# A change to a kernel

A Trainium2 kernel in raw Bass. Each change is traced through the code before it is run; then its result is given, and at the end why.

## The inputs

From the reference program:

~~~python
kernel_name = 'mk_gps_d2_gnn_r16_a26f34'
~~~

The reference program's inputs, by name, type and shape:

~~~text
x: float32 [3125, 256]
src: int32 [100000]
dst: int32 [100000]
edge_weight: float32 [100000]
L0_gnn_W_self: float32 [256, 256]
L0_gnn_W_neighbor: float32 [256, 256]
L0_gnn_bias: float32 [256]
L0_mix_W_qkv: float32 [256, 768]
L0_mix_b_qkv: float32 [768]
L0_mix_W_out: float32 [256, 256]
L0_mix_b_out: float32 [256]
L0_ffn_W1: float32 [256, 1024]
L0_ffn_b1: float32 [1024]
L0_ffn_Wg: float32 [1024, 8]
L0_ffn_bg: float32 [8]
L0_ffn_Wd: float32 [8, 1024, 256]
L0_ffn_bd: float32 [8, 256]
L1_gnn_weight: float32 [256, 256]
L1_gnn_bias: float32 [256]
L1_mix_Wq: float32 [256, 256]
L1_mix_bq: float32 [256]
L1_mix_Wk: float32 [256, 256]
L1_mix_bk: float32 [256]
L1_mix_Wv: float32 [256, 256]
L1_mix_bv: float32 [256]
L1_mix_Wo: float32 [256, 256]
L1_mix_bo: float32 [256]
L1_mix_W1: float32 [256, 1024]
L1_mix_b1: float32 [1024]
L1_mix_W2: float32 [1024, 256]
L1_mix_b2: float32 [256]
L1_mix_ln1_g: float32 [256]
L1_mix_ln1_b: float32 [256]
L1_mix_ln2_g: float32 [256]
L1_mix_ln2_b: float32 [256]
L1_ffn_Wg: float32 [256, 8]
L1_ffn_bg: float32 [8]
L1_ffn_W1: float32 [8, 256, 512]
L1_ffn_b1: float32 [8, 512]
L1_ffn_W2: float32 [8, 512, 256]
L1_ffn_b2: float32 [8, 256]
~~~

## The kernel

This version passes the check below. Parts that the changes do not touch are left out, as marked.

~~~python
import math
from contextlib import ExitStack
import concourse.bass as bass
from concourse import mybir
F32 = mybir.dt.float32
BF16 = mybir.dt.bfloat16
I32 = mybir.dt.int32
ALU = mybir.AluOpType
ACT = mybir.ActivationFunctionType
AX = mybir.AxisListType
N, E, D = 3125, 100000, 256
B = 125
NB = N // B
KC = D // 128
ET = 128
# ... lines 16 to 26 stand in the diff
FF = 1024
JF = FF // 128
# ... lines 29 to 31 left out
NS = NB // G
HALVES = ((0, 3 * B), (3 * B, G * B))
PT = 2 * B
MAXP = -(-N // PT)
CAP = N + PT
ALLP = 2 * N // PT + E0
DT = 20
AA, AB = 2, 4
# ... lines 40 to 43 left out
ds = bass.ds
def take(eng, sem, n=1):
    eng.wait_ge(sem, n)
    eng.sem_clear(sem)
class Chain:
    def __init__(self, eng, sem):
        self.eng, self.sem, self.n = eng, sem, 0
# ... lines 51 to 54 left out
    def restart(self):
        if self.n:
            self.eng.sem_clear(self.sem)
        self.n = 0
def program(nc, a, out):
    ctx = ExitStack()
    with ctx:
        def sb(name, shape, dt=F32):
            return ctx.enter_context(nc.sbuf_tensor(name, shape, dt))
        def sem(name):
            return ctx.enter_context(nc.semaphore(name))
        def pair(name):
            return [sem(name + "0"), sem(name + "1")]
        banks = [ctx.enter_context(nc.psum_tensor(f"bank{i}", [128, 512], F32)) for i in range(8)]
        ps_agg, ps_kv = banks[0], banks[7]
        ps_t, ps_h, ps_y = banks[1:3], banks[3:5], banks[5:7]
        feat0 = nc.dram_tensor("feat0", (N + 1, D), F32).ap()
        feat1 = nc.dram_tensor("feat1", (N + 1, D), F32).ap()
        rows_a = nc.dram_tensor("rows_a", (N, 2 * D), F32).ap()
        rows_b = nc.dram_tensor("rows_b", (N, 3 * D), F32).ap()
        agg_rows0 = nc.dram_tensor("agg_rows0", (N, D), F32).ap()
        agg_rows1 = nc.dram_tensor("agg_rows1", (N, D + 1), F32).ap()
        rows_x = nc.dram_tensor("rows_x", (N, D), F32).ap()
# ... lines 78 to 84 left out
        iota = sb("iota", [ET, B])
        base = sb("base", [ET, NB])
# ... lines 87 to 95 left out
        dst_f = sb("dst_f", [ET, NTP])
        w_f = sb("w_f", [ET, NTP])
        src_i = sb("src_i", [ET, NTP], I32)
        lo_tab = sb("lo_tab", [1, NB], I32)
        tail_n = sb("tail_n", [1, NB], I32)
        cum_tab = sb("cum_tab", [1, NB + 1], I32)
        cum_f = sb("cum_f", [1, NB + 1])
# ... lines 103 to 110 stand in the diff
        oh = sb("oh", [ET, CH + 1, B])
        inv_out = sb("inv_out", [B, NB])
# ... lines 113 to 152 left out
        arena = sb("arena", [128, 19020])
        def cut(at, n, parts=B):
            return arena[0:parts, at:at + n]
        row_a = cut(0, 2560).rearrange("p (i n) -> p i n", i=G)
        row_b = cut(2560, 3840).rearrange("p (i n) -> p i n", i=G)
        x1, y, f_out = (cut(n, 1280).rearrange("p (i n) -> p i n", i=G) for n in (6400, 7680, 8960))
        x_in = cut(8960, PT // B * D).rearrange("p (i n) -> p i n", i=2)
        y_out = cut(8960 + PT // B * D, PT // B * D).rearrange("p (i n) -> p i n", i=2)
        t4 = cut(10240, 2500, 128).rearrange("p (k n) -> p k n", k=4)
        ht = cut(12740, 5000, 128).rearrange("p (j n) -> p j n", j=8)
        ek = cut(12740, 2560).rearrange("p (i n) -> p i n", i=G)
        v1 = cut(15300, G * 258).rearrange("p (i c n) -> p i c n", i=G, c=2)
        t4f = cut(12740, 512, 128)
        bv_rows = cut(13252, 250, 128).rearrange("p (c n) -> p c n", c=2)
        sums = [(x1, y, row_a[:, :, 0:D], f_out),
                tuple(xg[0:B, G * k:G * k + G, 0:D] for k in range(4))]
        x_big = cut(0, 6400).rearrange("p (b d) -> p b d", b=NB)
# ... lines 170 to 172 left out
        kvf = cut(17740, 512, 128)
# ... lines 174 to 183 left out
        def scratch(rows, at, n):
            return xg[0:rows, at:at + n, :].rearrange("p a b -> p (a b)")
        e_i32 = [scratch(TR, 4 * i, 4)[:, 0:TC * ET].bitcast(I32) for i in range(2)]
# ... lines 187 to 197 stand in the diff
            sem(n) for n in ("x_loaded", "edges_loaded", "w_mix0_loaded", "w_hid0_loaded", "w_layer1_loaded",
                             "w_c_loaded", "biases_c_loaded", "b1_loaded"))
        const_full, edge_f_full, edge_ps_full, edge_ps_free = (
            sem(n) for n in ("consts_made", "edges_as_float", "edge_turn_full", "edge_turn_free"))
# ... lines 202 to 210 stand in the diff
            sem(n) for n in ("gather_buffer_clear", "w_prep", "w_prep_ps", "w_prep2", "setup_done"))
# ... lines 212 to 221 stand in the diff
        h_act, h_dve, h_free = pair("hidden_ps_full"), pair("proj_ps_full"), pair("hidden_ps_free")
        y_dve, y_free = pair("y_ps_full"), pair("y_ps_free")
# ... lines 224 to 250 left out
        dve_s, act_s = sem("vector_steps"), sem("scalar_steps")
# ... lines 252 to 266 left out
        block = ctx.enter_context(nc.Block())
        @block.sync
        def _(sp):
# ... lines 270 to 272 left out
            def sorted_rows(layer):
                sp.wait_ge(routes_full, layer + 1)
                for e in range(E0):
                    tail = sp.value_load(tail_tab[0:1, e:e + 1], min_val=CAP * e, max_val=CAP * e + N)
                    sp.dma_start(sorted_in[ds(tail, PT), :].rearrange("(i p) d -> p i d", p=B),
                                 zeros[:, :].unsqueeze(1).to_broadcast([B, PT // B, D])).then_inc(tails_stored, 16)
# ... lines 279 to 291 left out
            sp.wait_ge(edge_pad, 1)
            for e_r, n in zip(e_rows, ("dst", "src", "edge_weight")):
                sp.dma_start(e_r[TRF:TRF + 1, :], a[n][TRF * row_n:(TRF + 1) * row_n].unsqueeze(0)).then_inc(l_edge, 16)
                sp.dma_start(e_r[TRF + 1:TR, 0:E - (TRF + 1) * row_n],
                             a[n][(TRF + 1) * row_n:E].unsqueeze(0)).then_inc(l_edge, 16)
# ... lines 297 to 321 left out
            sp.dma_start(lo_tab[:, :], block_lo.rearrange("b o -> o b")).then_inc(blk_loaded, 16)
            sp.dma_start(tail_n[:, :], block_n.rearrange("b o -> o b")).then_inc(blk_loaded, 16)
# ... lines 324 to 342 left out
            for g in range(ALLP // 3):
                sp.dma_start(ov[g], zeros[:, :].unsqueeze(1).to_broadcast([B, 6, D])).then_inc(out_filled, 16)
# ... lines 345 to 420 left out
        def _(pool):
# ... lines 422 to 424 left out
            pool.memset(e_i32[1][TRF:TR, rest], NO_SRC)
            chain(pool.memset(e_f32[2][TRF:TR, rest], 0.0))
            pool.sem_inc(edge_pad, 1)
# ... lines 428 to 432 left out
            pool.iota(next_col[:, :], [[1, 1]], base=1, channel_multiplier=1, allow_small_or_imprecise_dtypes=True)
            pool.iota(region[:, :], [[CAP, E0]], base=0, channel_multiplier=0, allow_small_or_imprecise_dtypes=True)
            pool.iota(pair_at[:, :], [[PT, MAXP]], base=0, channel_multiplier=0, allow_small_or_imprecise_dtypes=True)
            chain(pool.affine_select(out=ident[:, :], in_=ident[:, :], compare_op=ALU.not_equal, fill=1.0,
                                     base=0, pattern=[[-1, 128]], channel_multiplier=1))
            pool.iota(iota[:, :], [[1, B]], base=0, channel_multiplier=0, allow_small_or_imprecise_dtypes=True)
            pool.iota(base[:, :], [[B, NB]], base=0, channel_multiplier=0, allow_small_or_imprecise_dtypes=True)
            chain(pool.iota(base_col[:, :], [[1, 1]], base=0, channel_multiplier=B, allow_small_or_imprecise_dtypes=True))
            pool.memset(dst_f[:, NT:], float(NO_DST))
            pool.memset(w_f[:, NT:], 0.0)
            chain(pool.memset(src_i[:, NT:], NO_SRC))
            chain.restart()
            pool.sem_inc(const_full, 1)
            pool.dma_start(sorted_in[0:1, :], zeros[0:1, :]).then_inc(scattered, 16)
            for f in (feat0, feat1):
                pool.dma_start(f[N:N + 1, :], zeros[0:1, :]).then_inc(pads_stored, 16)
            take(pool, scratch_free)
            pool.iota(t_iot, [[1, NT]], base=0, channel_multiplier=0,
# ... lines 451 to 453 left out
            chain.restart()
# ... lines 455 to 485 stand in the diff
                full = w_full[e % 2]
# ... lines 487 to 493 left out
            def scatter(n, src):
                take(pool, pos_full)
                for k in range(n):
                    for i in range(G):
                        pool.indirect_dma_start(
                            sorted_in, bass.IndirectOffsetOnAxis(ap=pos_cur[:, k, i:i + 1], axis=0),
                            src[:, i, :], None).then_inc(scattered, 16)
            def collect(s, j, dsts):
                take(pool, got_used[j])
                n = len(dsts)
                chain(pool.tensor_copy(pos_get[j][:, 0:n, :], pos_tab[:, 0:n, ds(s * G, G)]))
                chain.restart()
                for k, dst in enumerate(dsts):
                    for i in range(G):
# ... lines 508 to 514 stand in the diff
                expert_w(0, e)
            for b in range(AA * NS, NB):
                gather(0, b, feat0)
                if b >= AA * NS + AB and (b - AA * NS) % AB == 0:
# ... lines 519 to 529 left out
            with pool.Fori(1, NS) as s:
# ... lines 531 to 545 left out
            with pool.Fori(0, NS // 2) as p:
# ... lines 547 to 549 left out
        @block.tensor
        def _(pe):
            def mm(o, w, r, first, last, check=True):
                return pe.matmul(o, w, r, start=first, stop=last, skip_group_check=not check)
            def zero(ps, cols, start, stop):
                return mm(ps[:, 0:cols], zero_w[:, :], zero_r[:, 0:cols], start, stop, False)
            def turn(ps, at, src, n=B):
                return pe.transpose(ps[:, at:at + n], src, ident[0:n, 0:n])
            def turn_rows(*srcs):
                for i in range(G):
                    take(pe, t_free[i % 2])
# ... lines 561 to 567 left out
                    pe.sem_clear(t_full)
# ... lines 569 to 575 stand in the diff
                if g >= 2:
                    pe.wait_ge(edge_ps_free, g - 1)
                ps = ps_h[g % 2]
                for c in range(4):
                    last = pe.transpose(ps[0:ET, TR * c:TR * c + TR],
                                        e_f32[g // 2][:, ET * (4 * (g % 2) + c):ET * (4 * (g % 2) + c + 1)],
# ... lines 582 to 590 left out
            for r in range(KC):
                for c in range(KC):
                    mm(ps_y[1][:, D * r:D * r + D], t4f[:, 128 * (KC * r + c):128 * (KC * r + c) + 128],
                       wo[:, c, :], c == 0, c == KC - 1)
            for c in range(KC):
                last = mm(ps_t[0][0:B, 0:D], bv_rows[:, c, :], wo[:, c, :], c == 0, c == KC - 1)
            last.then_inc(w_prep_ps, 1)
            take(pe, setup_done)
            def aggregate(b, cols, layer, before):
                first = pe.value_load(cum_tab[0:1, ds(b, 1)], min_val=0, max_val=MAXT * NB)
                n = pe.value_load(tail_n[0:1, ds(b, 1)], min_val=1, max_val=MAXT)
                landed = (b + layer * NB + 1) * (16 * GS)
                landed = landed if isinstance(landed, int) else pe.snap(landed)
                take(pe, agg_free)
                for k in range(GR):
                    take(pe, oh_full[k])
# ... lines 607 to 627 stand in the diff
                    for half, (lo, hi) in enumerate(HALVES):
                        take(pe, h_free[half])
                        for c in range(KC):
                            last = mm(ps_h[half][:, 0:hi - lo], w[:, c, 128 * j:128 * j + 128], t4[:, c, lo:hi],
                                      c == 0, c == KC - 1)
                        last.then_inc(h_act[half], 1)
            def gates(lhs, n):
                take(pe, t_free[0])
                for i in range(G):
                    for j in range(n):
                        last = mm(ps_t[0][0:B, 8 * i:8 * i + 8], lhs(j, i), wg[:, j, :], j == 0, j == n - 1)
                last.then_inc(ps_full, 1)
            def ranks():
                take(pe, v_full)
                take(pe, t_free[0])
                for i in range(G):
                    o = ps_t[0][0:B, E0 * i:E0 * i + E0]
                    mm(o, upper[:, :], gate[:, i, :], True, i == 0)
                    for j in range(i):
                        mm(o, ones[0:B, :], gate[:, j, :], False, j == i - 1)
                for i in range(G):
                    last = mm(ps_t[0][0:B, E0 * G:E0 * G + E0], ones[0:B, :], gate[:, i, :], i == 0, i == G - 1)
                last.then_inc(ps_full, 1)
            def experts(layer, w1, w2, n):
                def turn_pair():
                    take(pe, xin_full, 16)
                    take(pe, t_free[0])
# ... lines 655 to 711 left out
            zero(ps_kv, 512, False, True).then_inc(sums_full, 1)
# ... lines 713 to 779 left out
            zero(ps_kv, NB, False, True).then_inc(deg_ps_full, 1)
# ... lines 781 to 784 left out
            zero(ps_kv, 258, False, True).then_inc(sums_full, 1)
# ... lines 786 to 853 left out
        def _(act):
            chain = Chain(act, act_s)
            def copy_turned(n):
                for i in range(G):
# ... lines 858 to 860 left out
                    act.sem_inc(t_free[i % 2], 1)
# ... lines 862 to 869 left out
            def units(slot, n, b, func):
                for j in range(n):
                    for half, (lo, hi) in enumerate(HALVES):
                        take(act, h_act[half])
                        last = act.activation(ht[:, slot + j, lo:hi], ps_h[half][:, 0:hi - lo], func, bias=b(j))
                        if j < n - 1 or half == 0:
                            last.then_inc(h_free[half], 1)
                chain(last)
                act.sem_inc(h_free[1], 1)
                act.sem_inc(ht_full[slot // 4], 1)
                chain.restart()
            def keep_aggregate(b, ap):
                cols = ap.shape[1]
# ... lines 883 to 885 left out
                act.sem_inc(agg_free, 1)
                act.dma_start(ap[ds(b * B, B), :], agg_t[:, 0:cols]).then_inc(aggt_free, 16)
# ... lines 888 to 892 left out
            def experts(layer, n, b):
                def copy_pair():
# ... lines 895 to 898 left out
                    act.sem_inc(t_free[0], 1)
# ... lines 900 to 904 left out
                for e in range(E0):
                    trips = act.value_load(pair_tab[0:1, e:e + 1], min_val=1, max_val=MAXP)
                    first = act.value_load(before_tab[0:1, e:e + 1], min_val=e, max_val=ALLP - E0 + e)
                    with act.Fori(0, trips) as t:
                        for j in range(n):
                            take(act, h_act[j % 2])
                            last = act.activation(ht[:, j, 0:PT], ps_h[j % 2][:, 0:PT], ACT.Gelu, bias=b(e, j))
                            if j < n - 1:
                                last.then_inc(h_free[j % 2], 1)
                        chain(last)
                        act.sem_inc(ht_full[0], 1)
                        act.sem_inc(h_free[(n - 1) % 2], 1)
                        copy_pair()
                        take(act, yout_full)
                        pair = nc.s_assert_within(act.snap(first + t), 0, ALLP - 1,
                                                  skip_runtime_bounds_check_because="ALLP pairs hold all rows")
# ... lines 921 to 1022 left out
        def _(dve):
            chain = Chain(dve, dve_s)
            ts, tt, stt = dve.tensor_scalar, dve.tensor_tensor, dve.scalar_tensor_tensor
# ... lines 1026 to 1114 left out
            chain.restart()
# ... lines 1116 to 1118 left out
            chain(dve.tensor_copy(n_f[:, :], tail_n[:, :]))
            chain(dve.tensor_tensor_scan(cum_f[:, 1:NB + 1], ones[0:1, 0:NB], n_f[:, :], 0.0, ALU.mult, ALU.add))
# ... lines 1121 to 1126 left out
            chain(ts(st4, st4, 1.0 / D, None, ALU.mult))
            chain(tt(wq4, wq4, st4.unsqueeze(3).to_broadcast([128, KC, 2, D]), ALU.subtract))
            bq2 = bias0[:, 0:512].rearrange("p (h n) -> p h n", h=2)
            chain(dve.tensor_reduce(st[:, 0, 0:2], bq2, AX.X, ALU.add))
            chain(ts(st[:, 0, 0:2], st[:, 0, 0:2], 1.0 / D, None, ALU.mult))
            chain(tt(bq2, bq2, st[:, 0, 0:2].unsqueeze(2).to_broadcast([B, 2, D]), ALU.subtract))
            take(dve, w_prep_ps)
            for c in range(KC):
                ts(bv_rows[:, c, :], ones[:, :], b1_col[:, c:c + 1], None, ALU.mult)
# ... lines 1136 to 1142 left out
            chain.restart()
            chain(dve.memset(st2[:, :], 0.0))
# ... lines 1145 to 1183 stand in the diff
                chain(dve.tensor_reduce(st[:, 1, :], src, AX.X, ALU.max))
                chain(tt(mask, src, wide(st[:, 1, :]), ALU.is_ge))
                chain(stt(out=mask, in0=mask, scalar=-8.0, in1=iota[0:B, 0:8].unsqueeze(1).to_broadcast([B, G, 8]),
                          op0=ALU.mult, op1=ALU.add))
                chain(dve.tensor_reduce(st[:, 2, :], mask, AX.X, ALU.min))
                chain(tt(mask, mask, wide(st[:, 2, :]), ALU.is_equal))
# ... lines 1190 to 1196 stand in the diff
                    take(dve, y_dve[i % 2])
                    if i == 0:
# ... lines 1199 to 1201 left out
                    if i < G - 1:
                        last.then_inc(y_free[i % 2], 1)
                chain(last)
# ... lines 1205 to 1211 stand in the diff
                chain(tt(st[:, 8, :], st[:, 6, :], st[:, 3, :], ALU.mult))
                chain(ts(st[:, 9, :], st[:, 8, :], 1e-12, None, ALU.max))
                chain(dve.reciprocal(st[:, 10, :], st[:, 9, :]))
                chain(tt(st[:, 11, :], st[:, 10, :], st[:, 6, :], ALU.mult))
                for i in range(G):
                    last = ts(ek[:, i, 0:D], row_b[:, i, D:2 * D], st[:, 7, i:i + 1], None, ALU.mult)
# ... lines 1218 to 1220 left out
                for i in range(G):
                    last = ts(row_a[:, i, D:2 * D], row_b[:, i, 0:D], st[:, 11, i:i + 1], None, ALU.mult)
                chain(last)
                dve.sem_inc(rowa_full, 1)
                take(dve, ps_full)
                chain(tt(st2[:, 0:2], st2[:, 0:2], ps_t[0][:, 0:2], ALU.add))
# ... lines 1227 to 1234 stand in the diff
            chain(ts(st2[:, 0:2], st2[:, 0:2], 1e-12, None, ALU.max))
            chain(dve.reciprocal(st2[:, 0:2], st2[:, 0:2]))
            for c in range(KC):
                last = ts(kvf[:, D * c:D * c + D], ps_kv[:, D * c:D * c + D], st2[:, c:c + 1], 1.0 / math.sqrt(N),
                          ALU.mult, ALU.mult)
# ... lines 1240 to 1243 left out
            dve.sem_inc(y_free[0], 1)
# ... lines 1245 to 1247 left out
            dve.sem_inc(y_free[1], 1)
# ... lines 1249 to 1252 left out
            big = 12582912.0
            chain(dve.tensor_copy(src_lo, src_i[:, 0:ND]))
# ... lines 1255 to 1269 stand in the diff
                pr = ps_t[0][0:B, 0:E0 * G].rearrange("p (i e) -> p i e", i=G)
                chain(tt(lg[:, :, :], pr, cnt[:, :].unsqueeze(1).to_broadcast([B, G, E0]), ALU.add))
                chain(tt(cnt[:, :], cnt[:, :], ps_t[0][0:B, E0 * G:E0 * G + E0], ALU.add))
                dve.sem_inc(t_free[0], 1)
                for k, mask in enumerate(masks):
                    chain(tt(mask, mask, lg[:, :, :], ALU.mult))
# ... lines 1276 to 1278 left out
                chain(dve.tensor_copy(pos_f[:, 0:n, ds(s * G, G)], st[:, 4:4 + n, :]))
                dve.sem_inc(pos_full, 1)
            def routes(n):
                chain(dve.tensor_copy(tail_tab[:, :], cnt[0:1, :]))
                chain(tt(count[:, :], cnt[:, :], region[:, :], ALU.subtract))
                chain(ts(count[:, :], count[:, :], -1.0, None, ALU.add))
                chain(tt(pair_msk[:, :, :], count[:, :].unsqueeze(2).to_broadcast([B, E0, MAXP]),
                         pair_at[:, :].unsqueeze(1).to_broadcast([B, E0, MAXP]), ALU.is_ge))
                chain(dve.tensor_reduce(pairs_f[:, :], pair_msk[:, :, :], AX.X, ALU.add))
                chain(ts(pairs_f[:, :], pairs_f[:, :], 1.0, None, ALU.max))
                chain(dve.tensor_copy(pair_tab[:, :], pairs_f[0:1, :]))
                chain(dve.memset(before_f[:, :], 0.0))
                chain(dve.tensor_tensor_scan(before_f[:, 1:E0 + 1], ones[0:B, 0:E0], pairs_f[:, :], 0.0,
                                             ALU.mult, ALU.add))
# ... lines 1293 to 1295 left out
                chain(ts(shift[:, 1:E0], pairs_f[:, 0:E0 - 1], float(PT), -float(CAP), ALU.mult, ALU.add))
                for e in range(1, E0):
                    chain(ts(pos_up[:, 0:n, :], pos_f[:, 0:n, :], region[:, e:e + 1], None, ALU.is_ge))
                    chain(ts(pos_up[:, 0:n, :], pos_up[:, 0:n, :], shift[:, e:e + 1], None, ALU.mult))
# ... lines 1300 to 1304 left out
            def experts(layer):
                for e in range(E0):
                    trips = dve.value_load(pair_tab[0:1, e:e + 1], min_val=1, max_val=MAXP)
                    dve.wait_ge(w_full[e % 2], loads(layer, e))
                    chain.restart()
                    with dve.Fori(0, trips):
                        take(dve, yout_free, 16)
                        for i in range(2):
                            take(dve, y_dve[i])
                            last = tt(y_out[:, i, :], ps_y[i][0:B, 0:D], be[:, e % 2, :], ALU.add)
                            if i == 0:
                                last.then_inc(y_free[0], 1)
                        chain(last)
                        dve.sem_inc(y_free[1], 1)
                        dve.sem_inc(yout_full, 1)
                        chain.restart()
                    dve.sem_inc(w_free[e % 2], 1)
                take(dve, yout_free, 16)
                dve.sem_inc(yout_free, 16)
                dve.sem_inc(sorted_done, 1)
# ... lines 1325 to 1340 stand in the diff
                take(dve, rowx_free, 16)
                each(lambda i: tt(x1[:, i, :], ps_y[i % 2][0:B, 0:D], row_a[:, i, 0:D], ALU.add), y_dve, y_free)
# ... lines 1343 to 1358 stand in the diff
                dve.sem_inc(t_free[0], 1)
                chain(dve.tensor_reduce(st[:, 1, :], lg[:, :, :], AX.X, ALU.max))
                chain(tt(lt[:, :, :], lg[:, :, :], wide(st[:, 1, :]), ALU.subtract))
# ... lines 1362 to 1365 left out
                chain(tt(lt[:, :, :], lt[:, :, :], wide(st[:, 3, :]), ALU.mult))
                first_max(lt[:, :, :], gate[:, :, :])
                dve.sem_inc(v_full, 1)
                chain(tt(lu[:, :, :], lt[:, :, :], gate[:, :, :], ALU.mult))
                chain(dve.tensor_reduce(st[:, 0, :], lu[:, :, :], AX.X, ALU.add))
                chain(dve.tensor_copy(p_tab[:, ds(s * G, G)], st[:, 0, :]))
                chain(dve.tensor_copy(lu[:, :, :], gate[:, :, :]))
# ... lines 1373 to 1379 stand in the diff
                if not isinstance(s, int):
                    landed = dve.snap(landed)
                take(dve, rowx_in, 16)
                take(dve, rowb_free, 16)
                chain(dve.tensor_copy(p_cur[:, :], p_tab[:, ds(s * G, G)]))
                dve.wait_ge(got[0], landed)
                for i in range(G):
                    last = stt(out=row_b[:, i, 0:D], in0=y[:, i, :], scalar=p_cur[:, i:i + 1], in1=x1[:, i, :],
                               op0=ALU.mult, op1=ALU.add)
# ... lines 1389 to 1396 left out
            def messages1(s):
                take(dve, fout_ok)
                iv = inv_out[:, ds(s * G, G)].unsqueeze(2).to_broadcast([B, G, D])
                chain(tt(f_out, row_b[:, :, D:2 * D], iv, ALU.mult))
                dve.sem_inc(fout_full, 1)
            def project1(s, more):
                take(dve, k4_used)
                dve.memset(v1[:, :, :, 128:129], 1.0)
                for i in range(G):
                    take(dve, h_dve[i % 2])
                    tt(row_a[:, i, :], ps_h[i % 2][0:B, :], bias1[:, 0:512], ALU.add).then_inc(h_free[i % 2], 1)
# ... lines 1408 to 1410 left out
                    if i < G - 1:
                        last.then_inc(y_free[i % 2], 1)
                chain(last)
                dve.sem_inc(y_free[0], 1)
                for n in (1, 0):
                    chain(ts(ek[:, :, D * n:D * n + D], row_a[:, :, D * n:D * n + D], 0.0, None, ALU.min))
                    dve.sem_inc(act_in2[n], 1)
                if more:
# ... lines 1419 to 1423 left out
                if more:
# ... lines 1425 to 1428 left out
                          op0=ALU.max, op1=ALU.add))
                dve.sem_inc(q_full, 1)
# ... lines 1431 to 1437 stand in the diff
            layer0(NS - 1, 0)
            take(dve, deg_ps_full)
            chain(ts(inv_out[:, :], ps_kv[0:B, 0:NB], 1.0, None, ALU.max))
# ... lines 1441 to 1448 left out
            chain.restart()
            with dve.Fori(0, NS - 1) as s:
# ... lines 1451 to 1463 left out
            for h in range(4):
                p = slice(DH * h, DH * h + DH)
                kv = ps_kv[p, 0:258].rearrange("p (c n) -> p c n", c=KC)
                dve.tensor_copy(kvd[p, :, DH * h:DH * h + DH], kv[:, :, DH * h:DH * h + DH])
                last = dve.tensor_copy(kvd[p, :, 128 + h:129 + h], kv[:, :, 128:129])
            chain(last)
            chain.restart()
# ... lines 1471 to 1484 stand in the diff
                    take(dve, h_dve[i % 2])
                    num = ps_h[i % 2][0:B, 0:264].rearrange("p (c n) -> p c n", c=KC)
                    chain(ts(lt[:, i, :].rearrange("p (c h) -> p c h", c=KC), num[:, :, 128:132], 1e-6, None, ALU.add))
                    chain(dve.reciprocal(lt[:, i, :], lt[:, i, :]))
                    for c in range(KC):
                        last = tt(y[:, i, 128 * c:128 * c + 128].rearrange("p (h n) -> p h n", h=4),
                                  num[:, c, 0:128].rearrange("p (h n) -> p h n", h=4),
                                  lt[:, i, 4 * c:4 * c + 4].unsqueeze(2).to_broadcast([B, 4, DH]), ALU.mult)
                    if i < G - 1:
                        last.then_inc(h_free[i % 2], 1)
# ... lines 1495 to 1520 stand in the diff
                chain(dve.reciprocal(rs[:, :], sd[:, :]))
                for i in range(G):
                    last = ts(agg_s[:, i, 0:D], agg_s[:, i, 0:D], rs[:, i:i + 1], None, ALU.mult)
                chain(last)
                dve.sem_inc(v_full, 1)
                each(lambda i: tt(row_a[:, i, 0:D], ps_y[i % 2][0:B, 0:D], bc[:, 0, :], ALU.add), y_dve, y_free)
                landed = s * (32 * G) + 16 * (NB + 1)
# ... lines 1528 to 1536 stand in the diff
                chain(stt(out=f_out, in0=row_a[:, :, 0:D], scalar=-1.0, in1=f_out, op0=ALU.add, op1=ALU.add))
                dve.sem_inc(fout_full, 1)
# ... lines 1539 to 1547 stand in the diff
                dve.sem_inc(t_free[0], 1)
                first_max(lg[:, :, :], lt[:, :, :])
                chain(stt(out=lg[:, :, :], in0=lt[:, :, :], scalar=-3.0e38, in1=lg[:, :, :], op0=ALU.mult, op1=ALU.add))
                first_max(lg[:, :, :], lu[:, :, :])
# ... lines 1552 to 1561 stand in the diff
            with dve.Fori(0, NS - 2) as p:
# ... lines 1563 to 1570 left out
            def sum_step(p, j, first, last):
# ... lines 1572 to 1576 left out
                dve.wait_ge(got[j], landed if isinstance(p, int) else dve.snap(landed))
# ... lines 1578 to 1582 left out
                chain.restart()
            for j in range(2):
                sum_step(0, j, True, False)
            with dve.Fori(1, NS // 2) as p:
# ... lines 1587 to 1589 left out
_NAMES = """x src dst edge_weight L0_gnn_W_self L0_gnn_W_neighbor L0_gnn_bias L0_mix_W_qkv L0_mix_b_qkv
# ... lines 1591 to 1608 left out
~~~

## The check

Each version is built for the chip and then run in the instruction-level simulator with its race detector on. The run must end, and the outputs must be finite and agree with the reference within bounds. A version can fail by a data race, a semaphore race, a deadlock, NaN or inf, wrong values, a read of memory that it has not written, or a refusal by the build. The simulator fills memory that was never written with NaN and refuses most reads of bytes that still belong to an earlier tile.

## Change 1, to the kernel above

~~~diff
--- before.py
+++ after.py
@@ -16,11 +16,11 @@
 TR, TC = 98, 8
 NT = TR * TC
 TRF = 96
+NO_DST, NO_SRC = 8192, N
 GS, GR = 8, 4
 CH = GS * GR
 NTP = NT + CH + 4
 MAXT = NT - CH + 1
-NO_DST, NO_SRC = 8192, N
 H0, E0 = 1024, 8
 H1, E1 = 512, 8
 J0, J1 = H0 // 128, H1 // 128
@@ -103,8 +103,9 @@
         n_f = sb("n_f", [1, NB])
         idx_cur = [sb(f"idx_cur{j}", [ET, CH], I32) for j in range(2)]
         idx_tail = sb("idx_tail", [ET, 1], I32)
-        dst_cur = sb("dst_cur", [ET, CH])
-        w_cur = sb("w_cur", [ET, CH])
+        dst_cur = [sb(f"dst_cur{j}", [ET, CH]) for j in range(2)]
+        w_cur = [sb(f"w_cur{j}", [ET, CH]) for j in range(2)]
+        iota_cur = [sb(f"iota_cur{j}", [ET, B]) for j in range(3)]
         dst_tail = sb("dst_tail", [ET, 1])
         w_tail = sb("w_tail", [ET, 1])
         xg = sb("xg", [ET, CH + 1, D + 1])
@@ -187,11 +188,13 @@
         e_f32 = [scratch(TR, 8 + 4 * i, 4)[:, 0:TC * ET] for i in range(3)]
         e_rows = (e_i32[0], e_i32[1], e_f32[2])
         ND = 40 * DT
-        src_hi, src_lo = cut(8960, ND, ET), cut(2560, ND, ET)
+        dig_lo, dig_hi = (cut(2560 + i * (ND // 2), ND // 2, ET).bitcast(BF16) for i in range(2))
         oh_lo = [cut(2560 + ND + i * (DT * B // 2), DT * B // 2, ET).bitcast(BF16)
-                 .rearrange("p (t l) -> p t l", t=DT) for i in range(2)]
+                 .rearrange("p (l t) -> p l t", t=DT) for i in range(2)]
         oh_hi = [cut(18300 + i * (DT * NB // 2), DT * NB // 2, ET).bitcast(BF16)
-                 .rearrange("p (t l) -> p t l", t=DT) for i in range(2)]
+                 .rearrange("p (l t) -> p l t", t=DT) for i in range(2)]
+        iota_t = cut(8960, DT * B // 2, ET).bitcast(BF16).rearrange("p (l t) -> p l t", t=DT)
+        src_lo, src_hi = cut(2560 + ND, ND, ET), cut(2560 + 2 * ND, ND, ET)
         range_t = scratch(NB, 0, 16)
         t_min, t_max, t_msk, t_val, t_iot = (range_t[:, NT * i:NT * i + NT] for i in range(5))
         l_x, l_edge, l_w0, l_wh, l_l1, l_c, l_bc, l_b1 = (
@@ -202,9 +205,9 @@
         minmax_full, minmax_stored, minmax_loaded, tile_iota, scratch_free, tabs_full = (
             sem(n) for n in ("tile_range_made", "tile_range_stored", "tile_range_loaded", "tile_numbers_made",
                              "edge_rows_free", "edge_tables_made"))
+        edge_pad, pads_stored = sem("edge_rows_padded"), sem("pad_rows_stored")
         blk_full, blk_stored, blk_loaded, tabs_ready = (
             sem(n) for n in ("block_range_made", "block_range_stored", "block_range_loaded", "block_tables_ready"))
-        edge_pad, pads_stored = sem("edge_rows_padded"), sem("pad_rows_stored")
         feat0_full, feat0_stored = sem("feat0_made"), sem("feat0_stored")
         deg_full, deg_free, deg_ps_full = pair("degree_onehot_full"), pair("degree_onehot_free"), sem("degree_counted")
         xg_clear, w_prep, w_prep_ps, w_prep2, setup_done = (
@@ -212,10 +215,9 @@
         xg_full = [sem(f"rows_full{k}") for k in range(GR)]
         xg_free = [sem(f"rows_free{k}") for k in range(GR)]
         oh_full = [sem(f"onehot_full{k}") for k in range(GR)]
-        oh_free = [sem(f"onehot_free{k}") for k in range(GR)]
         idx_full, tail_idx = sem("indices_full"), sem("tail_index_full")
         tail_full, tail_free = sem("tail_rows_full"), sem("tail_rows_free")
-        tail_oh_full, tail_oh_free = sem("tail_onehot_full"), sem("tail_onehot_free")
+        tail_oh_full = sem("tail_onehot_full")
         pool_s = sem("pool_steps")
         agg_full, agg_free = sem("agg_ps_full"), sem("agg_ps_free")
         t_act, t_free = pair("turned_ps_full"), pair("turned_ps_free")
@@ -455,31 +457,45 @@
             pool.wait_ge(feat0_stored, 80)
             pool.wait_ge(blk_loaded, 32)
             pool.wait_ge(pads_stored, 32)
-            def indices(g):
-                lo = pool.value_load(lo_tab[0:1, g % NB:g % NB + 1], min_val=0, max_val=NT - 1)
-                pool.tensor_copy(idx_cur[g % 2][:, :], src_i[:, ds(lo, CH)]).then_inc(idx_full, 1)
+            def tables(g):
+                j, b = g % 2, g % NB
+                lo = pool.value_load(lo_tab[0:1, b:b + 1], min_val=0, max_val=NT - 1)
+                pool.tensor_copy(idx_cur[j][:, :], src_i[:, ds(lo, CH)]).then_inc(idx_full, 1)
+                pool.tensor_copy(dst_cur[j][:, :], dst_f[:, ds(lo, CH)]).then_inc(idx_full, 1)
+                pool.tensor_copy(w_cur[j][:, :], w_f[:, ds(lo, CH)]).then_inc(idx_full, 1)
+                pool.tensor_scalar(iota_cur[g % 3][:, :], iota[:, :], float(B * b), None, ALU.add).then_inc(idx_full, 1)
+            def onehot(g, s, dst, w):
+                if g < NB:
+                    return pool.tensor_scalar(oh[:, s, :], iota_cur[g % 3][:, :], dst, w, ALU.is_equal, ALU.mult)
+                return pool.tensor_scalar(oh[:, s, :], iota_cur[g % 3][:, :], dst, None, ALU.is_equal)
             def gather(layer, b, feat):
                 g = layer * NB + b
+                j = g % 2
                 lo = pool.value_load(lo_tab[0:1, b:b + 1], min_val=0, max_val=NT - 1)
                 n = pool.value_load(tail_n[0:1, b:b + 1], min_val=1, max_val=MAXT)
-                take(pool, idx_full)
+                take(pool, idx_full, 4)
                 for k in range(GR):
                     take(pool, xg_free[k])
                     if k == GR - 1 and g + 1 < 2 * NB:
-                        indices(g + 1)
+                        tables(g + 1)
                     for s in range(GS * k, GS * k + GS):
                         pool.indirect_dma_start(
                             xg[:, s, 0:D], None, feat,
-                            bass.IndirectOffsetOnAxis(ap=idx_cur[g % 2][:, s:s + 1], axis=0)).then_inc(xg_full[k], 16)
+                            bass.IndirectOffsetOnAxis(ap=idx_cur[j][:, s:s + 1], axis=0)).then_inc(xg_full[k], 16)
+                        last = onehot(g, s, dst_cur[j][:, s:s + 1], w_cur[j][:, s:s + 1])
+                    last.then_inc(oh_full[k], 1)
                 with pool.Fori(0, n) as c:
                     at = nc.s_assert_within(pool.snap(lo + c + CH), 0, NTP - 1,
                                             skip_runtime_bounds_check_because="a block's last tile lies inside the table")
                     take(pool, tail_free)
                     pool.tensor_copy(idx_tail[:, :], src_i[:, ds(at, 1)]).then_inc(tail_idx, 1)
-                    take(pool, tail_idx)
+                    pool.tensor_copy(dst_tail[:, :], dst_f[:, ds(at, 1)]).then_inc(tail_idx, 1)
+                    pool.tensor_copy(w_tail[:, :], w_f[:, ds(at, 1)]).then_inc(tail_idx, 1)
+                    take(pool, tail_idx, 3)
                     pool.indirect_dma_start(
                         xg[:, CH, 0:D], None, feat,
                         bass.IndirectOffsetOnAxis(ap=idx_tail[:, 0:1], axis=0)).then_inc(tail_full, 16)
+                    onehot(g, CH, dst_tail[:, 0:1], w_tail[:, 0:1]).then_inc(tail_oh_full, 1)
             def expert_w(layer, e):
                 if layer or e >= 2:
                     take(pool, w_free[e % 2])
@@ -508,7 +524,7 @@
                         pool.indirect_dma_start(
                             dst[:, i, :], None, sorted_out,
                             bass.IndirectOffsetOnAxis(ap=pos_get[j][:, k, i:i + 1], axis=0)).then_inc(got[j], 16)
-            indices(0)
+            tables(0)
             for b in range(AA * NS):
                 gather(0, b, feat0)
             for e in range(2):
@@ -569,7 +585,7 @@
             def at(k, i):
                 return t4[:, k, B * i:B * i + B]
             pe.wait_ge(const_full, 1)
-            for s in xg_free + oh_free + [tail_free, tail_oh_free, agg_free] + t_free + h_free + y_free:
+            for s in xg_free + [tail_free, agg_free] + t_free + h_free + y_free:
                 pe.sem_inc(s, 1)
             take(pe, edge_f_full)
             for g in range(6):
@@ -607,21 +623,17 @@
                     pe.wait_ge(xg_full[k], landed)
                     for s in range(GS * k, GS * k + GS):
                         last = mm(ps_agg[0:B, 0:cols], oh[:, s, :], xg[:, s, 0:cols], s == 0, False, False)
-                        if k and s == GS * k:
-                            last.then_inc(oh_free[k - 1], 1)
                     last.then_inc(xg_free[k], 1)
                 with pe.Fori(0, n) as c:
                     take(pe, tail_oh_full)
                     pe.wait_ge(tail_full, pe.snap((before + first + c + 1) * 16))
                     mm(ps_agg[0:B, 0:cols], oh[:, CH, :], xg[:, CH, 0:cols], False, False, False).then_inc(tail_free, 1)
-                    zero(ps_agg, cols, False, False).then_inc(tail_oh_free, 1)
-                zero(ps_agg, cols, False, False).then_inc(oh_free[GR - 1], 1)
                 zero(ps_agg, cols, False, True).then_inc(agg_full, 1)
             def degrees():
                 for j in range(2):
                     take(pe, deg_full[j])
                     for t in range(DT):
-                        last = mm(ps_kv[0:B, 0:NB], oh_lo[j][:, t, :], oh_hi[j][:, t, :], False, False, False)
+                        last = mm(ps_kv[0:B, 0:NB], oh_lo[j][:, :, t], oh_hi[j][:, :, t], False, False, False)
                     last.then_inc(deg_free[j], 1)
             def hidden(w):
                 for j in range(w.shape[2] // 128):
@@ -1145,39 +1157,6 @@
             dve.sem_inc(setup_done, 1)
             dve.sem_inc(xa_used, 1)
             chain.restart()
-            def onehots(b, weighted):
-                lo = dve.value_load(lo_tab[0:1, ds(b, 1)], min_val=0, max_val=NT - 1)
-                chain.restart()
-                if weighted:
-                    dve.tensor_copy(w_cur[:, :], w_f[:, ds(lo, CH)])
-                chain(ts(dst_cur[:, :], dst_f[:, ds(lo, CH)], base[:, ds(b, 1)], None, ALU.subtract))
-                for k in range(GR):
-                    take(dve, oh_free[k])
-                    for s in range(GS * k, GS * k + GS):
-                        if weighted:
-                            last = ts(oh[:, s, :], iota[:, :], dst_cur[:, s:s + 1], w_cur[:, s:s + 1],
-                                      ALU.is_equal, ALU.mult)
-                        else:
-                            last = ts(oh[:, s, :], iota[:, :], dst_cur[:, s:s + 1], None, ALU.is_equal)
-                    last.then_inc(oh_full[k], 1)
-                chain.restart()
-            def tails(b, weighted):
-                lo = dve.value_load(lo_tab[0:1, ds(b, 1)], min_val=0, max_val=NT - 1)
-                n = dve.value_load(tail_n[0:1, ds(b, 1)], min_val=1, max_val=MAXT)
-                chain.restart()
-                with dve.Fori(0, n) as c:
-                    at = nc.s_assert_within(dve.snap(lo + c + CH), 0, NTP - 1,
-                                            skip_runtime_bounds_check_because="a block's last tile lies inside the table")
-                    take(dve, tail_oh_free)
-                    if weighted:
-                        dve.tensor_copy(w_tail[:, :], w_f[:, ds(at, 1)])
-                    chain(ts(dst_tail[:, :], dst_f[:, ds(at, 1)], base[:, ds(b, 1)], None, ALU.subtract))
-                    if weighted:
-                        ts(oh[:, CH, :], iota[:, :], dst_tail[:, 0:1], w_tail[:, 0:1],
-                           ALU.is_equal, ALU.mult).then_inc(tail_oh_full, 1)
-                    else:
-                        ts(oh[:, CH, :], iota[:, :], dst_tail[:, 0:1], None, ALU.is_equal).then_inc(tail_oh_full, 1)
-                    chain.restart()
             def wide(t):
                 return t.unsqueeze(2).to_broadcast([B, G, 8])
             def first_max(src, mask):
@@ -1190,7 +1169,6 @@
             with dve.Fori(0, NS) as s:
                 take(dve, xa_in, 32)
                 dve.sem_inc(v_full, 1)
-                onehots(s * AA, True)
                 for i in range(G):
                     take(dve, h_dve[i % 2])
                     tt(row_b[:, i, 0:512], ps_h[i % 2][0:B, :], bias0[:, 0:512], ALU.add).then_inc(h_free[i % 2], 1)
@@ -1205,7 +1183,6 @@
                 dve.sem_inc(y_free[0], 1)
                 dve.sem_inc(act_in, 1)
                 chain(tt(row_a[:, :, 0:D], row_a[:, :, 0:D], x1, ALU.add))
-                tails(s * AA, True)
                 take(dve, act_out)
                 chain(ts(st[:, 4:6, :], st[:, 0:2, :], 1e-7, None, ALU.add))
                 chain(dve.reciprocal(st[:, 6:8, :], st[:, 4:6, :]))
@@ -1227,8 +1204,6 @@
                 dve.sem_inc(t_free[0], 1)
                 take(dve, k4_used)
                 dve.sem_inc(xa_used, 1)
-                onehots(s * AA + 1, True)
-                tails(s * AA + 1, True)
             take(dve, sums_full)
             dve.sem_inc(loop_a_done, 1)
             root()
@@ -1255,15 +1230,18 @@
             chain(ts(src_hi, src_lo, 1.0 / B, 0.004 - 0.5, ALU.mult, ALU.add))
             chain(ts(src_hi, src_hi, big, -big, ALU.add, ALU.add))
             chain(stt(out=src_lo, in0=src_hi, scalar=-float(B), in1=src_lo, op0=ALU.mult, op1=ALU.add))
+            dve.tensor_copy(dig_hi, src_hi)
+            dve.tensor_copy(dig_lo, src_lo)
+            chain(dve.tensor_copy(iota_t, iota[:, :].unsqueeze(2).to_broadcast([ET, B, DT])))
             for j in range(2):
                 dve.sem_inc(deg_free[j], 1)
             chain.restart()
             def degrees(t0):
                 for j in range(2):
                     take(dve, deg_free[j])
-                    for o, dig, n in ((oh_lo[j], src_lo, B), (oh_hi[j], src_hi, NB)):
-                        last = tt(o, iota[:, 0:n].unsqueeze(1).to_broadcast([ET, DT, n]),
-                                  dig[:, ds(t0 + j * DT, DT)].unsqueeze(2).to_broadcast([ET, DT, n]), ALU.is_equal)
+                    for o, dig, n in ((oh_lo[j], dig_lo, B), (oh_hi[j], dig_hi, NB)):
+                        last = tt(o, iota_t[:, 0:n, :],
+                                  dig[:, ds(t0 + j * DT, DT)].unsqueeze(1).to_broadcast([ET, n, DT]), ALU.is_equal)
                     last.then_inc(deg_full[j], 1)
             def positions(s, masks):
                 take(dve, ps_full)
@@ -1325,16 +1303,9 @@
                 dve.sem_inc(got_used[0], 1)
                 dve.sem_inc(rowx_used, 1)
             def layer0(s, more):
-                def hots(i):
-                    if 0 < i < more or i == AB == more:
-                        onehots(s * AB + AA * NS + i, True)
-                    if 0 < i < more:
-                        tails(s * AB + AA * NS + i, True)
                 def degs(i):
                     if more:
                         degrees(s * (10 * DT) + i * (2 * DT))
-                if more:
-                    tails(s * AB + AA * NS, True)
                 degs(0)
                 take(dve, rowa_in, 32)
                 dve.sem_inc(v_full, 1)
@@ -1343,16 +1314,13 @@
                 dve.sem_inc(rowx_full, 1)
                 if not isinstance(s, int) or s < NS - 1:
                     dve.sem_inc(rowa_used, 1)
-                hots(1)
                 degs(1)
                 landed = s * (16 * G) + 16
                 dve.wait_ge(scattered, landed if isinstance(s, int) else dve.snap(landed))
                 dve.tensor_copy(p_cur[:, 0:1], ones[0:B, 0:1])
                 norm(y, x1)
                 dve.sem_inc(v_full, 1)
-                hots(2)
                 degs(2)
-                hots(3)
                 take(dve, ps_full)
                 pg = ps_t[0][0:B, 0:8 * G].rearrange("p (i e) -> p i e", i=G)
                 chain(tt(lg[:, :, :], pg, bg_bc[:, :].unsqueeze(1).to_broadcast([B, G, 8]), ALU.add))
@@ -1373,7 +1341,6 @@
                 degs(3)
                 positions(s, (lu[:, :, :],))
                 degs(4)
-                hots(4)
                 chain.restart()
             def result0(s):
                 landed = (s + 1) * (16 * G)
@@ -1431,7 +1398,6 @@
                 if more:
                     messages1(s + 1)
                 chain.restart()
-            onehots(AA * NS, True)
             with dve.Fori(0, NS - 2) as s:
                 layer0(s, AB)
             layer0(NS - 2, AB - 1)
@@ -1471,14 +1437,6 @@
             dve.wait_ge(l_c, 16 * 7)
             dve.wait_ge(l_bc, 16 * 7)
             def mixer(b, stages):
-                def hots(i):
-                    if i in stages[1:]:
-                        onehots(b + stages.index(i), False)
-                    if i in stages:
-                        tails(b + stages.index(i), False)
-                    if i == stages[-1] + 1:
-                        onehots(b + len(stages), False)
-                hots(0)
                 take(dve, rowb_in, 16)
                 dve.sem_inc(v_full, 1)
                 for i in range(G):
@@ -1495,26 +1453,19 @@
                 chain(last)
                 dve.sem_inc(h_free[0], 1)
                 dve.sem_inc(v_full, 1)
-                hots(1)
                 take(dve, rowx_free, 16)
                 each(lambda i: tt(x1[:, i, :], ps_y[i % 2][0:B, 0:D], row_b[:, i, D:2 * D], ALU.add), y_dve, y_free)
                 chain(tt(x1, x1, across(bc[:, 1, :]), ALU.add))
-                hots(2)
                 norm(x1, x1, bc[:, 3, :], bc[:, 4, :])
                 dve.sem_inc(v_full, 1)
-                hots(3)
                 each(lambda i: tt(y[:, i, :], ps_y[i % 2][0:B, 0:D], x1[:, i, :], ALU.add), y_dve, y_free)
                 chain(tt(y, y, across(bc[:, 2, :]), ALU.add))
-                hots(4)
                 norm(y, y, bc[:, 5, :], bc[:, 6, :])
                 chain(tt(x1, y, row_b[:, :, 0:D], ALU.add))
                 dve.sem_inc(rowx_full, 1)
                 dve.sem_inc(rowb_used, 1)
-                hots(5)
                 chain.restart()
             def graph(s, b, n):
-                if n:
-                    tails(b, False)
                 take(dve, aggs_in, 32)
                 chain(ts(sd[:, :], agg_s[:, :, D], 1.0, None, ALU.max))
                 root()
@@ -1528,9 +1479,6 @@
                 dve.wait_ge(scattered, landed if isinstance(s, int) else dve.snap(landed))
                 chain(ts(row_a[:, :, D:2 * D], row_a[:, :, 0:D], 0.0, None, ALU.min))
                 dve.sem_inc(act_in, 1)
-                if n > 1:
-                    onehots(b + 1, False)
-                    tails(b + 1, False)
                 take(dve, act_out)
                 chain(stt(out=row_a[:, :, 0:D], in0=row_a[:, :, 0:D], scalar=0.0, in1=row_a[:, :, D:2 * D],
                           op0=ALU.max, op1=ALU.add))
@@ -1539,9 +1487,6 @@
                 norm(row_a[:, :, D:2 * D], f_out)
                 dve.sem_inc(v_full, 1)
                 dve.sem_inc(rowx_used, 1)
-                if n > 2:
-                    onehots(b + 2, False)
-                    tails(b + 2, False)
                 take(dve, ps_full)
                 pg = ps_t[0][0:B, 0:8 * G].rearrange("p (i e) -> p i e", i=G)
                 chain(tt(lg[:, :, :], pg, bg_bc[:, :].unsqueeze(1).to_broadcast([B, G, 8]), ALU.add))
@@ -1552,10 +1497,7 @@
                 chain(tt(gate[:, :, :], lt[:, :, :], lu[:, :, :], ALU.add))
                 dve.sem_inc(v_full, 1)
                 positions(s, (lt[:, :, :], lu[:, :, :]))
-                if n and not isinstance(b, int):
-                    onehots(b + n, False)
                 chain.restart()
-            onehots(0, False)
             dve.sem_inc(rowx_used, 1)
             with dve.Fori(0, 2) as s:
                 mixer(s * len(FOUR), FOUR)
~~~

### Trace

1. The diff, hunk by hunk.
 - `NO_DST, NO_SRC` moves below `MAXT`.
 - `dst_cur`, `w_cur` become pairs; `iota_cur` is a new triple of `[128,125]` F32.
 - Arena: `dig_lo`, `dig_hi`, `iota_t` are new bf16 views; `src_lo`, `src_hi` move; `oh_lo`, `oh_hi` turn from (t l) to (l t).
 - The `edge_pad` line moves; `oh_free[0..3]` and `tail_oh_free` go.
 - GpSimd: `indices` becomes `tables` (four increments of `idx_full`); `gather` builds the one-hots and raises `oh_full`, `tail_oh_full`.
 - TensorE: initial increments, release matmuls, degree operands.
 - VectorE: `onehots`, `tails` and every call to them go; the degree digits become bf16.

2. Constants and arena. ND = 40*20 = 800. `dig_lo` takes words 2560..2960, `dig_hi` 2960..3360, `oh_lo` 3360..5860, `iota_t` 8960..10210 (t4 begins at 10240), `oh_hi` 18300..18800. The new `src_lo` (3360..4160) and `src_hi` (4160..4960) lie under `oh_lo`. Is a digit lost? The copies to `dig_*` precede `chain(dve.tensor_copy(iota_t, ...))` in VectorE's own FIFO, and the one-hot writes come after that wait. The F32 digits are dead by then. Digits reach 25 and 124, and bf16 holds integers to 256 exactly. A padding source of 3125 gives hi 25, lo 0, and hi 25 matches none of 0..24.

3. Degree shapes. Output `[128,n,20]`, `iota_t[:, 0:n, :]` and the digits broadcast on axis 1 agree: element (l,t) is l == digit t. `oh_lo[j][:, :, t]` is 125 columns at a step of 20 elements on one partition axis, and `oh_hi[j][:, :, t]` is 25 columns. The result is again 125 by 25. Values and shapes agree.

4. `tables` against `gather`. `tables(0)` raises `idx_full` to 4, and `take(pool, idx_full, 4)` clears it; `tables(1)` is issued later, at k = 3 of gather 0. No two groups of four mix. For g = 1, `tables(2)` rewrites set 0. Are its readers from gather 0 finished? `take(pool, xg_free[3])` precedes it; that came from the matmul that had waited for `oh_full[3]` and the landed rows of block 0. Every one-hot and indirect DMA of the four main chunks is therefore done.

5. `iota_cur`. The tail of block g-1 is not covered by `xg_free[3]` of block g-1, since TensorE runs tails after chunk 3. `tables(g+1)` writes slot (g+1)%3, last used by block g-2. TensorE finished that block's tail before it started g-1, so three slots suffice. For the last block, g = 49, `g + 1 < 2 * NB` is false and nothing is prepared.

6. Release of `oh`. Chunk k is rewritten after `take(pool, xg_free[k])`, raised by the eighth matmul of that chunk. The Trainium skill's TensorE page states that matmuls complete in program order, so one increment covers both operands. For the tail slot, `tail_free` sits on the matmul reading `oh[:, CH, :]`, and `take(pool, tail_idx, 3)` covers the three copies. The removed semaphores have no remaining waits in the printed lines: TensorE waits on `oh_full` and `tail_oh_full`, now raised by GpSimd.

7. First reads of `dst_f` and `w_f` on GpSimd. `blk_loaded` ≥ 32 comes after block ranges that are made from destination tiles. The lines that write the first `NT` columns of `w_f` and those that order them before the pool are left out, so this stays open and carries no finding.

8. One-hot values. `iota + 125*b == dst` replaces `iota == dst - 125*b`; all are integers below 2^24. Layer 1 omits the weight, as before. The operands are in SBUF with `[128,1]` scalars. These values agree.

9. The removed VectorE calls also contained chain resets. `onehots` ran `chain.restart()` on entry and exit, and `tails` ran it on entry and inside its loop. Which bodies lose their only reset? `layer0`, `mixer` and `graph` still end with `chain.restart()`. The loop `with dve.Fori(0, NS) as s:` that waits for `xa_in` formerly met a restart in `onehots(s * AA, True)` at its top, and ended in `tails(s * AA + 1, True)`. Now its end reads `chain(tt(st2[:, 0:2], ...))`, `dve.sem_inc(t_free[0], 1)`, `take(dve, k4_used)`, `dve.sem_inc(xa_used, 1)`, then `take(dve, sums_full)` outside. No printed reset stands between the last chain call and the back edge, and none stands at the top.

10. The numbers. `Chain` holds a Python count `n` and one semaphore `dve_s`; `restart` clears the semaphore and sets `n` to 0. The body of `__call__` is left out; its use shows an increment followed by a wait for the count. Let K be the count at the end of the body after its last reset; the `st2` call makes K at least 1. If the body has no hidden reset, K is 10 or more from printed calls alone. Trip 1 starts at 0, and waits for 1, 2, ..., K are true waits. Trip 2 replays the same instructions with the same immediates, but `dve_s` starts at K. The wait for 1 is met by trip 1's increments, as is every wait up to K.

11. Does something else order the pairs? In trip 2, `chain(ts(st[:, 4:6, :], ...))` is followed by `chain(dve.reciprocal(st[:, 6:8, :], st[:, 4:6, :]))`. Only the chain wait stands between the write of `st[:, 4:6]` and its read. The VectorE page states that the DRAIN does not make a same-engine read after write safe and that a semaphore removes the measured staleness. Earlier in the trip, `chain(last)` and `chain(tt(row_a[:, :, 0:D], ...))` depend on the same stale counts. A hidden reset in lines 1199–1201 or 1218–1220 would only move the affected part: the first chain calls of trip 2 would still start from trip 1's remainder. NS = 25/5 = 5, so trip 2 always occurs.

12. After the loop the Python count is K while the semaphore holds about 5K, so the `st2` steps that follow `root()` pass their waits early as well, until the next restart.

13. Weighing. The handover to GpSimd closes in its buffers and counts, the degree layout agrees, and `w_f` stays unseen. The missing reset is certain from the second trip of that VectorE loop on. The stale increments are already complete and ordered on the same engine, so the likelier report is two unordered accesses to SBUF, such as `st` or `row_a`; a semaphore report is second and wrong values third. The forecast is a data race.

Verdict before the run: it fails with a data race (chance of passing: 5 in 100).

### Result

The version failed with a data race.

~~~text
RaceCondition: Single-core race (core 0)
READ(arena) without proper synchronization with prior op WRITE(arena) which is DVE instruction #172, but this READ is only synchronized with DVE instructions through #169.
Prior Instruction I-19848 : DVE TensorTensor out=[dt.float32@arena_set+1536:[[19020, 125], [1, 256]]] in=[dt.float32@bank6_set+256:[[512, 125], [1, 256]], dt.float32@bias_set+768:[[1792, 125], [1, 256]]] op=AluOpType.add  update:S[y_ps_free1]++1
Current Instruction I-19859 : DVE TensorTensor out=[dt.float32@arena_set:[[19020, 125], [512, 5], [1, 256]]] in=[dt.float32@arena_set:[[19020, 125], [512, 5], [1, 256]], dt.float32@arena_set+6400:[[19020, 125], [1, 1280]]] op=AluOpType.add  update:S[vector_steps]++1
~~~

## Trying a fix

Steps 9 to 11 found this fault. Write #172 is the `ps_y` addition for i = 3 into `row_a` (offset 1536 = 3*512); the read is `chain(tt(row_a[:, :, 0:D], ...))`, ordered only through #169. The VectorE loop that ends in `dve.sem_inc(xa_used, 1)` needs a reset before its back edge.

~~~diff
--- before.py
+++ after.py
@@ -1205,4 +1205,5 @@
                 take(dve, k4_used)
                 dve.sem_inc(xa_used, 1)
+                chain.restart()
             take(dve, sums_full)
             dve.sem_inc(loop_a_done, 1)
~~~

The `st2` chain call has waited for the whole count when `chain.restart()` clears `vector_steps`, so the clear races with nothing. Each trip, and the `st2` steps after the loop, then start at 0 as in the kernel before the change. `layer0`, `mixer` and `graph` keep their own resets. The remaining risk is what the first fault hid: the unseen ordering of `w_f` before GpSimd, or an order that the removed VectorE waits supplied. A pass is likelier. Chance of passing: 77 in 100.

The patched version passed the check.

The pass confirms that the per-trip reset cures the reported fault, and by the count in the code the early waits after the loop go with it; the patched version was not run on a chip. The pass also bears out that the full count has arrived when the clear runs, which the forecast took from a left-out `Chain` body. The patch adds no wait and gives up no part of the change. A `chain.restart()` at the loop's top alone would emit no `sem_clear`, since the count is 0 when that line is traced.

## Why change 1 failed

`restart` clears the semaphore and the count together, while a hardware loop replays fixed wait values, so the semaphore has to stand at the traced count, here 0, when a trip starts. That rule comes from the code. Before the change, the second `onehots` and `tails` calls cleared it at the loop's end; the `restart` on entry to `onehots` at the top cleared nothing, because the count was 0 when it was traced.

On a chip this loop would likely be exposed too (not run): the Trainium skill's VectorE page says that one intervening op removes the measured staleness, but the write of `st[:, 4:6, :]` and the `reciprocal` that reads it are adjacent.

The trace in hindsight. Steps 9 to 11 decided it, and they hold: no reset before the back edge, stale waits from the second trip on, and `row_a` among the exposed accesses. Recounted, the printed calls give 10 chain steps per trip, and NS = 25/5 = 5. Step 1 misreads one hunk: `NO_DST, NO_SRC` moves up, from below `MAXT` to above `GS, GR`; nothing in the forecast rests on it.

Step 10 rested on the left-out body of `Chain` and on left-out loop lines; the message and the passing run bear it out. The message does not print the trip; the second is likely, since the count starts at zero on entry. Step 7's doubt about `dst_f` and `w_f` on GpSimd is settled for the simulator by the patched version's pass, not for a chip.

To carry over. When helper calls are removed from a hardware loop, check whether they carried the only reset of a counted semaphore: with fixed wait values and no reset per trip, every wait from the second trip on can pass on old increments.
